# Pre-norm transformer layer: causal rotary attention plus trigonometric amplitude feed-forward

A Trainium2 kernel in Tile, and a series of changes to it. Each change is traced through the code, then its result is given.

The kernel walks 16 units of 512 rows, four per batch entry, and inside each unit four quads of four heads. For a quad, `scores` forms transposed score tiles in PSUM, the scalar engine takes their exponential, and `values` accumulates the weighted values and row sums in `av`; the row maximum enters as a seventeenth row of each head's slot in `qts`, computed one quad ahead by `max_steps`. Between these calls the loop issues slices of `mine`: output projection and feed-forward of the previous unit, and normalization, QKV projection and rotary embedding of the next. Score and QKV tiles share three two-bank "sc" slots, `av` has one bank, and all other PSUM tiles share one "m" bank. The scheduler derives semaphores from the written order of reads and writes, and a slot passes on once the readers of its earlier tile are done.

## The reference

~~~python
import numpy as np
import jax
import jax.numpy as jnp
def _softmax(x, axis=-1):
    return jax.nn.softmax(x, axis=axis)
def _gelu(x):
    return jax.nn.gelu(x, approximate=True)
def _silu(x):
    return jax.nn.silu(x)
def _sigmoid(x):
    return jax.nn.sigmoid(x)
def _layernorm(x, axis=-1, eps=1e-05):
    m = jnp.mean(x, axis=axis, keepdims=True)
    v = jnp.var(x, axis=axis, keepdims=True)
    return (x - m) / jnp.sqrt(v + eps)
def _scatter_add(tgt, idx, src, axis=0):
    return tgt.at[idx].add(src)
def _segment_sum(src, seg, n):
    return jax.ops.segment_sum(src, seg, n)
kernel_name = 'mk_seq_preln_d1_jaxref_r4_1837bf'
def setup_inputs(seed: int=0):
    np.random.seed(seed)
    _w = jnp.asarray
    def _L0_attn_setup():
        import jax, jax.numpy as jnp
        import numpy as np
        MAX_WAVELENGTH = 10000.0
        NEG_INF = -1000000000.0
        def apply_rope(x):
            S, D = (x.shape[1], x.shape[-1])
            inv_freq = 1.0 / MAX_WAVELENGTH ** (jnp.arange(0, D, 2, dtype=jnp.float32) / D)
            t = jnp.arange(S, dtype=jnp.float32)[:, None] * inv_freq[None, :]
            emb = jnp.concatenate([t, t], axis=-1)
            cos = jnp.cos(emb)[None, :, None, :].astype(x.dtype)
            sin = jnp.sin(emb)[None, :, None, :].astype(x.dtype)
            x1, x2 = jnp.split(x, 2, axis=-1)
            rotated = jnp.concatenate([-x2, x1], axis=-1)
            return x * cos + rotated * sin
        key = jax.random.key(seed)
        k1, k2, k3 = jax.random.split(key, 3)
        B, S, dim = (2, 512, 256)
        x = jax.random.normal(k1, (B, S, dim), dtype=jnp.float32)
        w_qkv = jax.random.normal(k2, (dim, 3 * dim), dtype=jnp.float32) * dim ** (-0.5)
        w_proj = jax.random.normal(k3, (dim, dim), dtype=jnp.float32) * dim ** (-0.5)
        b_proj = jnp.zeros((dim,), dtype=jnp.float32)
        return {'x': x, 'w_qkv': w_qkv, 'w_proj': w_proj, 'b_proj': b_proj}
    _L0_attn_in = _L0_attn_setup()
    def _L0_ffn_setup():
        import jax, jax.numpy as jnp
        import numpy as np
        INPUT_SIZE = 256
        OUTPUT_SIZE = 256
        key = jax.random.key(seed)
        kx, kt, kp, ktn, kpn = jax.random.split(key, 5)
        x = jax.random.normal(kx, (8, 512, INPUT_SIZE), dtype=jnp.float32)
        theta = jax.random.normal(kt, (INPUT_SIZE, OUTPUT_SIZE), dtype=jnp.float32) * 0.02
        phi = jax.random.normal(kp, (INPUT_SIZE, OUTPUT_SIZE), dtype=jnp.float32) * 0.02
        theta_noise = jax.random.normal(ktn, (INPUT_SIZE, OUTPUT_SIZE), dtype=jnp.float32) * 0.01
        phi_noise = jax.random.normal(kpn, (INPUT_SIZE, OUTPUT_SIZE), dtype=jnp.float32) * 0.01
        return {'x': x, 'theta': theta, 'phi': phi, 'theta_noise': theta_noise, 'phi_noise': phi_noise}
    _L0_ffn_in = _L0_ffn_setup()
    _d = {'L0_attn_x': _L0_attn_in['x'], 'L0_attn_w_qkv': _L0_attn_in['w_qkv'], 'L0_attn_w_proj': _L0_attn_in['w_proj'], 'L0_attn_b_proj': _L0_attn_in['b_proj'], 'L0_ffn_theta': _L0_ffn_in['theta'], 'L0_ffn_phi': _L0_ffn_in['phi'], 'L0_ffn_theta_noise': _L0_ffn_in['theta_noise'], 'L0_ffn_phi_noise': _L0_ffn_in['phi_noise']}
    _x0 = _d['L0_attn_x']
    _d['L0_attn_x'] = jax.random.normal(jax.random.fold_in(jax.random.key(seed), 1), (4, 2048, 256), dtype=_x0.dtype)
    del _x0
    return _d
def reference(L0_attn_x, L0_attn_w_qkv, L0_attn_w_proj, L0_attn_b_proj, L0_ffn_theta, L0_ffn_phi, L0_ffn_theta_noise, L0_ffn_phi_noise):
    def _L0_attn_ref(x, w_qkv, w_proj, b_proj):
        import jax, jax.numpy as jnp
        import numpy as np
        MAX_WAVELENGTH = 10000.0
        NEG_INF = -1000000000.0
        def apply_rope(x):
            S, D = (x.shape[1], x.shape[-1])
            inv_freq = 1.0 / MAX_WAVELENGTH ** (jnp.arange(0, D, 2, dtype=jnp.float32) / D)
            t = jnp.arange(S, dtype=jnp.float32)[:, None] * inv_freq[None, :]
            emb = jnp.concatenate([t, t], axis=-1)
            cos = jnp.cos(emb)[None, :, None, :].astype(x.dtype)
            sin = jnp.sin(emb)[None, :, None, :].astype(x.dtype)
            x1, x2 = jnp.split(x, 2, axis=-1)
            rotated = jnp.concatenate([-x2, x1], axis=-1)
            return x * cos + rotated * sin
        B, S, dim = x.shape
        heads = 16
        head_dim = dim // heads
        scale = head_dim ** (-0.5)
        qkv = x @ w_qkv
        qkv = qkv.reshape(B, S, 3, heads, head_dim)
        Q, K, V = (qkv[:, :, 0], qkv[:, :, 1], qkv[:, :, 2])
        Q = apply_rope(Q)
        K = apply_rope(K)
        attn = jnp.einsum('bqhd,bkhd->bhqk', Q, K) * scale
        causal = jnp.tril(jnp.ones((S, S), dtype=bool))[None, None]
        attn = jnp.where(causal, attn, jnp.asarray(NEG_INF, attn.dtype))
        attn = jax.nn.softmax(attn, axis=-1)
        out = jnp.einsum('bhqk,bkhd->bqhd', attn, V).reshape(B, S, dim)
        return out @ w_proj + b_proj
    def _L0_ffn_ref(x, theta, phi, theta_noise, phi_noise):
        import jax, jax.numpy as jnp
        import numpy as np
        INPUT_SIZE = 256
        OUTPUT_SIZE = 256
        real = jnp.einsum('bti,io->bto', x, jnp.cos(theta + theta_noise))
        imag = jnp.einsum('bti,io->bto', x, jnp.sin(phi + phi_noise))
        return jnp.sqrt(real * real + imag * imag)
    x = L0_attn_x
    x = x + _L0_attn_ref(_layernorm(x, axis=-1), L0_attn_w_qkv, L0_attn_w_proj, L0_attn_b_proj)
    x = x + _L0_ffn_ref(_layernorm(x, axis=-1), L0_ffn_theta, L0_ffn_phi, L0_ffn_theta_noise, L0_ffn_phi_noise)
    return x
_drawn_inputs = setup_inputs
def setup_inputs(seed=0):
    import zlib
    import numpy as np
    out = dict(_drawn_inputs(seed))
    spreads = {'L0_attn_b_proj': (0.0, 0.1)}
    factors = {'L0_ffn_theta': 8.0, 'L0_ffn_theta_noise': 8.0}
    for name, (base, spread) in spreads.items():
        noise = np.random.default_rng([zlib.crc32(name.encode()), seed]).standard_normal(out[name].shape)
        drawn = base * np.exp(spread * noise) if base else spread * noise
        out[name] = jnp.asarray(drawn.astype(out[name].dtype))
    for name, factor in factors.items():
        out[name] = (out[name] * factor).astype(out[name].dtype)
    return out
~~~

## The kernel

This version passes the check below.

~~~python
import math
from contextlib import ExitStack
import concourse.bass as bass
import concourse.tile as tile
from concourse import mybir
from concourse.masks import make_identity
from concourse._compat import with_exitstack
F32 = mybir.dt.float32
AF = mybir.ActivationFunctionType
ALU = mybir.AluOpType
AX = mybir.AxisListType
P = 128
QB = 512
RT = QB // P
HEADS = 16
HD = 16
SLOT = 32
NQUAD = HEADS // 4
EPS = 1e-5
NEG_INF = -1.0e9
TWO_PI_1 = 6.28125
TWO_PI_2 = 0.0019340515136718750
TWO_PI_3 = 2.0 * math.pi - TWO_PI_1 - TWO_PI_2
ROUND = 12582912.0
SIN_MAX = 3.1415925
@with_exitstack
def tile_preln_layer(
    ctx: ExitStack,
    tc: tile.TileContext,
    x: bass.AP,
    w_qkv: bass.AP,
    w_proj: bass.AP,
    b_proj: bass.AP,
    theta: bass.AP,
    phi: bass.AP,
    theta_noise: bass.AP,
    phi_noise: bass.AP,
    rope_cos: bass.AP,
    rope_sin: bass.AP,
    out: bass.AP,
):
    nc = tc.nc
    B, S, DIM = x.shape
    NB = S // QB
    NC = DIM // P
    SCALE = HD ** -0.5
    PSUM = bass.MemoryType.PSUM
    const = ctx.enter_context(tc.tile_pool(name="const", bufs=1))
    kv = ctx.enter_context(tc.tile_pool(name="kv", bufs=NB + 1))
    blk = ctx.enter_context(tc.tile_pool(name="blk", bufs=2))
    work = ctx.enter_context(tc.tile_pool(name="work", bufs=2))
    probs = ctx.enter_context(tc.tile_pool(name="probs", bufs=4))
    ps_sc = ctx.enter_context(tc.tile_pool(name="ps_sc", bufs=3, space=PSUM))
    ps_av = ctx.enter_context(tc.tile_pool(name="ps_av", bufs=1, space=PSUM))
    ps_m = ctx.enter_context(tc.tile_pool(name="ps_m", bufs=1, space=PSUM))
    units = [(b, qb) for b in range(B) for qb in range(NB)]
    NU = len(units)
    def rows(t, u):
        b, qb = units[u]
        return t[b, qb * QB : (qb + 1) * QB, :].rearrange("(r p) d -> p r d", p=P)
    xs, xst, qts, kts, vs, atts, ys, yst, amps, rstds = ({} for _ in range(10))
    def load_x(u):
        xs[u] = blk.tile([P, RT, DIM], F32, tag="x", name=f"x_{u}", bufs=4)
        nc.sync.dma_start(out=xs[u], in_=rows(x, u))
    load_x(0)
    ident = const.tile([P, P], F32, name="ident")
    make_identity(nc, ident)
    eps_t = const.tile([P, 1], F32, name="eps_t")
    nc.gpsimd.memset(eps_t, EPS)
    bound = const.tile([P, P], F32, name="bound")
    nc.gpsimd.memset(bound, 3.0e38)
    nc.gpsimd.affine_select(
        out=bound,
        in_=bound,
        compare_op=ALU.is_ge,
        fill=NEG_INF / SCALE,
        base=0,
        pattern=[[-1, P]],
        channel_multiplier=1,
    )
    wqkv_sb = const.tile([P, NC, 3 * DIM], F32, name="wqkv_sb")
    nc.scalar.dma_start(out=wqkv_sb, in_=w_qkv.rearrange("(c p) n -> p c n", p=P))
    cos_sb = const.tile([P, S // P, HD], F32, name="cos_sb")
    nc.scalar.dma_start(out=cos_sb, in_=rope_cos.rearrange("(t p) d -> p t d", p=P))
    sin_sb = const.tile([P, S // P, HD], F32, name="sin_sb")
    nc.scalar.dma_start(out=sin_sb, in_=rope_sin.rearrange("(t p) d -> p t d", p=P))
    wproj_sb = const.tile([P, NC, DIM], F32, name="wproj_sb")
    nc.scalar.dma_start(out=wproj_sb, in_=w_proj.rearrange("(c p) n -> p c n", p=P))
    bias_sb = const.tile([P, DIM], F32, name="bias_sb")
    nc.scalar.dma_start(out=bias_sb, in_=b_proj.partition_broadcast(P))
    qks = []
    for i in range(2):
        t = const.tile([P, 2 * HEADS, SLOT], F32, name=f"qk_{i}")
        nc.gpsimd.memset(t, 0.0)
        nc.gpsimd.memset(t[:, HEADS:, HD : HD + 1], -1.0)
        qks.append(t)
    maxs = []
    for i in range(2):
        t = const.tile([P, RT * 4, SLOT], F32, name=f"rowmax_{i}")
        nc.gpsimd.memset(t, 0.0)
        maxs.append(t)
    trig = const.tile([P, NC, 2 * DIM], F32, name="trig")
    def make_trig():
        for i, (a, n) in enumerate(((theta, theta_noise), (phi, phi_noise))):
            ang = work.tile([P, NC, DIM], F32, tag="t2", name=f"ang_{i}")
            noise = work.tile([P, NC, DIM], F32, tag="sq", name=f"noise_{i}")
            turns = work.tile([P, NC, DIM], F32, tag="t1", name=f"turns_{i}")
            nc.scalar.dma_start(out=ang, in_=a.rearrange("(c p) n -> p c n", p=P))
            nc.scalar.dma_start(out=noise, in_=n.rearrange("(c p) n -> p c n", p=P))
            nc.vector.tensor_add(ang, ang, noise)
            nc.vector.tensor_scalar(
                turns, ang, 1.0 / (2.0 * math.pi), 0.25 if i == 0 else 0.0, ALU.mult, ALU.add
            )
            nc.vector.tensor_scalar(turns, turns, ROUND, None, ALU.add)
            nc.vector.tensor_scalar(turns, turns, ROUND, None, ALU.subtract)
            for part in (TWO_PI_1, TWO_PI_2, TWO_PI_3):
                nc.vector.scalar_tensor_tensor(ang, turns, -part, ang, ALU.mult, ALU.add)
            if i == 0:
                nc.vector.tensor_scalar(ang, ang, math.pi / 2.0, None, ALU.add)
            nc.vector.tensor_scalar(ang, ang, SIN_MAX, -SIN_MAX, ALU.min, ALU.max)
            nc.scalar.activation(trig[:, :, i * DIM : (i + 1) * DIM], ang, AF.Sin)
    def moments(src, dst, r):
        st = work.tile([P, nc.vector.BN_STATS_DIM], F32, tag="st", name="st")
        nc.vector.bn_stats(st, src[:, r, :])
        nc.vector.bn_aggr(dst[:, r, :], st)
    def x_moments(u):
        xst[u] = work.tile([P, RT, 2], F32, tag="xst", name=f"xst_{u}")
        for r in range(RT):
            moments(xs[u], xst[u], r)
    def rstd(key, st):
        sd = work.tile([P, RT], F32, tag="sd", name=f"sd_{key}")
        nc.scalar.activation(sd, st[:, :, 1], AF.Sqrt, bias=eps_t)
        rstds[key] = work.tile([P, RT], F32, tag=f"rstd{key[0]}", name=f"rstd_{key}")
        nc.vector.reciprocal(rstds[key], sd)
    def normalized_T(key, src, st, r):
        xn = work.tile([P, DIM], F32, tag="xn", name=f"xn_{key}_{r}")
        nc.vector.tensor_scalar(
            xn, src[:, r, :], st[:, r, 0:1], rstds[key][:, r : r + 1], ALU.subtract, ALU.mult
        )
        return transposed(xn, f"{key}_{r}")
    def transposed(src, name):
        pt = ps_m.tile([P, NC, P], F32, tag="m", name=f"pt_{name}")
        for c in range(NC):
            nc.tensor.transpose(pt[:, c, :], src[:, c * P : (c + 1) * P], ident)
        dst = work.tile([P, NC, P], F32, tag="srcT", name=f"srcT_{name}")
        nc.scalar.copy(dst, pt)
        return dst
    def project_steps(u, r):
        b, qb = units[u]
        tt = qb * RT + r
        got = {}
        def start():
            if r == 0:
                qts[u] = blk.tile([P, NQUAD, QB], F32, tag="qt", name=f"qt_{u}")
                kts[u] = kv.tile([P, NQUAD, QB], F32, tag="kt", name=f"kt_{u}")
                vs[u] = kv.tile([P, RT, HEADS, SLOT], F32, tag="v", name=f"v_{u}")
                nc.gpsimd.memset(vs[u][:, :, :, HD:SLOT], 1.0)
            got["xT"] = normalized_T(("x", u), xs[u], xst[u], r)
        def qkv():
            pq = ps_sc.tile([P, 2, 512], F32, tag="sc", name=f"pq_{u}_{r}")
            for lo, hi, o in ((0, 2 * DIM, pq[:, 0, :]), (2 * DIM, 3 * DIM, pq[:, 1, 0:DIM])):
                for c in range(NC):
                    nc.tensor.matmul(
                        o,
                        lhsT=got["xT"][:, c, :],
                        rhs=wqkv_sb[:, c, lo:hi],
                        start=(c == 0),
                        stop=(c == NC - 1),
                    )
            qk_in = pq[:, 0, :].rearrange("p (h d) -> p h d", d=HD)
            half = HD // 2
            t1 = work.tile([P, 2 * HEADS, HD], F32, tag="t1", name=f"t1_{u}_{r}")
            t2 = work.tile([P, 2 * HEADS, HD], F32, tag="t2", name=f"t2_{u}_{r}")
            cs = cos_sb[:, tt, :].unsqueeze(1).to_broadcast([P, 2 * HEADS, HD])
            sn = sin_sb[:, tt, :].unsqueeze(1).to_broadcast([P, 2 * HEADS, HD])
            nc.vector.tensor_tensor(t1, qk_in, cs, ALU.mult)
            nc.vector.tensor_tensor(
                t2[:, :, 0:half], qk_in[:, :, half:HD], sn[:, :, 0:half], ALU.mult
            )
            nc.vector.tensor_tensor(
                t2[:, :, half:HD], qk_in[:, :, 0:half], sn[:, :, half:HD], ALU.mult
            )
            nc.scalar.copy(
                vs[u][:, r, :, 0:HD], pq[:, 1, 0:DIM].rearrange("p (h d) -> p h d", d=HD)
            )
            nc.gpsimd.tensor_tensor(qks[r % 2][:, :, 0:HD], t1, t2, ALU.add)
        def lay(which):
            src = qks[r % 2][:, which * HEADS : (which + 1) * HEADS, :]
            pt = ps_m.tile([P, NQUAD, P], F32, tag="m", name=f"pqk_{u}_{r}_{which}")
            for g in range(NQUAD):
                nc.tensor.transpose(
                    pt[:, g, :], src[:, 4 * g : 4 * g + 4, :].rearrange("p h d -> p (h d)"), ident
                )
            dst = (qts if which == 0 else kts)[u][:, :, r * P : (r + 1) * P]
            if which == 0:
                nc.scalar.copy(dst, pt)
            else:
                nc.vector.tensor_copy(dst, pt)
        def end():
            if r == RT - 1:
                nc.gpsimd.tensor_tensor(
                    xs[u], xs[u], bias_sb.unsqueeze(1).to_broadcast([P, RT, DIM]), ALU.add
                )
        def lay_k():
            lay(1)
            end()
        return [start, qkv, lambda: lay(0), lay_k]
    def out_proj_steps(u, r):
        got = {}
        def start():
            if r == 0:
                ys[u] = blk.tile([P, RT, DIM], F32, tag="y", name=f"y_{u}")
                yst[u] = work.tile([P, RT, 2], F32, tag="yst", name=f"yst_{u}")
            got["aT"] = transposed(atts[u][:, r, :], f"att_{u}_{r}")
        def product():
            po = ps_m.tile([P, DIM], F32, tag="m", name=f"po_{u}_{r}")
            for c in range(NC):
                nc.tensor.matmul(
                    po,
                    lhsT=got["aT"][:, c, :],
                    rhs=wproj_sb[:, c, :],
                    start=(c == 0),
                    stop=(c == NC - 1),
                )
            nc.vector.tensor_tensor(ys[u][:, r, :], po, xs[u][:, r, :], ALU.add)
            moments(ys[u], yst[u], r)
        return [start, product]
    def ffn_steps(u, r):
        got = {}
        def start():
            if r == 0:
                amps[u] = blk.tile([P, RT, DIM], F32, tag="amp", name=f"amp_{u}")
            got["yT"] = normalized_T(("y", u), ys[u], yst[u], r)
        def product():
            pf = ps_m.tile([P, 2 * DIM], F32, tag="m", name=f"pf_{u}_{r}")
            for c in range(NC):
                nc.tensor.matmul(
                    pf,
                    lhsT=got["yT"][:, c, :],
                    rhs=trig[:, c, :],
                    start=(c == 0),
                    stop=(c == NC - 1),
                )
            sq = work.tile([P, 2 * DIM], F32, tag="sq", name=f"sq_{u}_{r}")
            nc.scalar.activation(sq, pf, AF.Square)
            nc.gpsimd.tensor_tensor(amps[u][:, r, :], sq[:, 0:DIM], sq[:, DIM:], ALU.add)
        return [start, product]
    def finish(u):
        nc.scalar.activation(amps[u], amps[u], AF.Sqrt)
        nc.gpsimd.tensor_tensor(amps[u], amps[u], ys[u], ALU.add)
        nc.sync.dma_start(out=rows(out, u), in_=amps[u])
    def other_steps(done, ahead):
        steps = []
        if done is not None:
            for r in range(RT):
                steps += out_proj_steps(done, r)
        if ahead is not None:
            steps.append(lambda: x_moments(ahead))
        def roots():
            if ahead is not None:
                rstd(("x", ahead), xst[ahead])
            if done is not None:
                rstd(("y", done), yst[done])
        steps.append(roots)
        if ahead is not None:
            for r in range(RT):
                steps += project_steps(ahead, r)
        if done is not None:
            for r in range(RT):
                steps += ffn_steps(done, r)
            steps.append(lambda: finish(done))
        return steps
    def max_steps(n):
        u, g = divmod(n, NQUAD)
        b, qb = units[u]
        pmax = work.tile([P, RT, 4, NB], F32, tag="pmax", name=f"pmax_{n}")
        steps = []
        def step(r, c):
            w = QB if c < qb else (r + 1) * P
            kt = kts[u - qb + c]
            tiles = []
            for pair in range(2):
                sc = ps_sc.tile([P, 2, 512], F32, tag="sc", name=f"sm_{n}_{r}_{c}_{pair}")
                for j in range(2):
                    lo = SLOT * (2 * pair + j)
                    nc.tensor.matmul(
                        sc[:, j, 0:w],
                        lhsT=qts[u][lo : lo + HD, g, r * P : (r + 1) * P],
                        rhs=kt[lo : lo + HD, g, 0:w],
                        start=True,
                        stop=True,
                    )
                tiles.append(sc)
            for pair, sc in enumerate(tiles):
                if c == qb:
                    tri = sc[:, :, r * P : (r + 1) * P]
                    nc.vector.tensor_tensor(
                        tri, tri, bound.unsqueeze(1).to_broadcast([P, 2, P]), ALU.min
                    )
                nc.vector.tensor_reduce(
                    pmax[:, r, 2 * pair : 2 * pair + 2, c], sc[:, :, 0:w], AX.X, ALU.max
                )
        for r in range(RT):
            for c in range(qb + 1):
                steps.append(lambda r=r, c=c: step(r, c))
        def gather():
            m = maxs[n % 2]
            flat = pmax.rearrange("p r h c -> p (r h) c")
            if qb == 0:
                nc.vector.tensor_copy(m[:, :, HD], flat[:, :, 0])
            else:
                nc.vector.tensor_reduce(m[:, :, HD], flat[:, :, 0 : qb + 1], AX.X, ALU.max)
        def join():
            pm = ps_m.tile([P, QB], F32, tag="m", name=f"pm_{n}")
            for r in range(RT):
                nc.tensor.transpose(
                    pm[:, r * P : (r + 1) * P],
                    maxs[n % 2][:, 4 * r : 4 * r + 4, :].rearrange("p h d -> p (h d)"),
                    ident,
                )
            nc.vector.tensor_tensor(qts[u][:, g, :], qts[u][:, g, :], pm, ALU.add)
        return steps, gather, join
    class Attend:
        def __init__(self, n):
            self.n = n
            self.u, self.g = divmod(n, NQUAD)
            self.qb = units[self.u][1]
            self.tiles = [(c, k) for c in range(self.qb + 1) for k in range(RT)]
            self.count = len(self.tiles)
            self.av = None
            self.p = {}
        def scores(self, t):
            c, k = self.tiles[t]
            off = k * P if c == self.qb else 0
            kt = kts[self.u - self.qb + c]
            tiles = []
            for pair in range(2):
                sc = ps_sc.tile([P, 2, 512], F32, tag="sc", name=f"sc_{self.n}_{t}_{pair}")
                for j in range(2):
                    lo = SLOT * (2 * pair + j)
                    nc.tensor.matmul(
                        sc[:, j, off:QB],
                        lhsT=kt[lo : lo + HD + 1, self.g, k * P : (k + 1) * P],
                        rhs=qts[self.u][lo : lo + HD + 1, self.g, off:QB],
                        start=True,
                        stop=True,
                    )
                tiles.append(sc)
            prs = []
            for pair, sc in enumerate(tiles):
                pr = probs.tile([P, 2, QB], F32, tag="pr", name=f"pr_{self.n}_{t}_{pair}")
                nc.scalar.activation(pr[:, :, off:QB], sc[:, :, off:QB], AF.Exp, scale=SCALE)
                if c == self.qb:
                    tri = pr[:, :, off : off + P]
                    nc.gpsimd.affine_select(
                        out=tri,
                        in_=tri,
                        compare_op=ALU.is_ge,
                        fill=0.0,
                        base=0,
                        pattern=[[0, 2], [1, P]],
                        channel_multiplier=-1,
                    )
                prs.append(pr)
            self.p[t] = (prs, off)
        def values(self, t):
            c, k = self.tiles[t]
            prs, off = self.p.pop(t)
            if self.av is None:
                self.av = ps_av.tile([P, QB], F32, tag="av", name=f"av_{self.n}")
            for h in range(4):
                nc.tensor.matmul(
                    self.av[SLOT * h : SLOT * (h + 1), off:QB],
                    lhsT=vs[self.u - self.qb + c][:, k, 4 * self.g + h, :],
                    rhs=prs[h // 2][:, h % 2, off:QB],
                    start=(t == 0),
                    stop=(t == len(self.tiles) - 1),
                )
        def take(self):
            self.avs = work.tile([P, QB], F32, tag="avs", name=f"avs_{self.n}")
            nc.scalar.copy(self.avs, self.av)
        def normalize(self):
            u, g = self.u, self.g
            if g == 0:
                atts[u] = blk.tile([P, RT, DIM], F32, tag="att", name=f"att_{u}")
            pt = ps_m.tile([P, RT, 4, SLOT], F32, tag="m", name=f"pa_{self.n}")
            for r in range(RT):
                nc.tensor.transpose(
                    pt[:, r, :, :].rearrange("p h d -> p (h d)"),
                    self.avs[:, r * P : (r + 1) * P],
                    ident,
                )
            rs = work.tile([P, RT, 4], F32, tag="rs", name=f"rs_{self.n}")
            nc.vector.reciprocal(rs, pt[:, :, :, HD])
            dst = atts[u][:, :, g * 4 * HD : (g + 1) * 4 * HD]
            nc.vector.tensor_tensor(
                dst.rearrange("p r (h d) -> p r h d", d=HD),
                pt[:, :, :, 0:HD],
                rs.unsqueeze(3).to_broadcast([P, RT, 4, HD]),
                ALU.mult,
            )
    for s in other_steps(None, 0):
        s()
    for u in range(1, min(3, NU)):
        load_x(u)
    make_trig()
    steps, gather, join = max_steps(0)
    for s in steps:
        s()
    gather()
    join()
    N = NU * NQUAD
    late = None
    for u in range(NU):
        other = other_steps(u - 1 if u > 0 else None, u + 1 if u + 1 < NU else None)
        per_quad = -(-len(other) // (NQUAD - 1))
        for g in range(NQUAD):
            n = u * NQUAD + g
            at = Attend(n)
            mine = other[g * per_quad : (g + 1) * per_quad]
            steps, gather, join = max_steps(n + 1) if n + 1 < N else ([], None, None)
            last = max(1, (at.count * 7) // 8)
            n_max = n_other = 0
            for i in range(at.count):
                at.scores(i)
                while n_max < len(steps) and n_max * last < (i + 1) * len(steps):
                    steps[n_max]()
                    n_max += 1
                if gather is not None and n_max == len(steps):
                    gather()
                    gather = None
                if i > 0:
                    at.values(i - 1)
                if i == 1 and late is not None:
                    late.normalize()
                    late = None
                while i > 0 and n_other < len(mine) and n_other * at.count < (i + 1) * len(mine):
                    mine[n_other]()
                    n_other += 1
            if join is not None:
                join()
            at.values(at.count - 1)
            at.take()
            late = at
        if u + 3 < NU:
            load_x(u + 3)
    late.normalize()
    for s in other_steps(NU - 1, None):
        s()
_INS = [
    "L0_attn_x",
    "L0_attn_w_qkv",
    "L0_attn_w_proj",
    "L0_attn_b_proj",
    "L0_ffn_theta",
    "L0_ffn_phi",
    "L0_ffn_theta_noise",
    "L0_ffn_phi_noise",
]
_OUTS = [((4, 2048, 256), "float32")]
def _rope_tables(seq, dim):
    import numpy as np
    inv = np.float32(1.0) / np.power(
        np.float32(10000.0), np.arange(0, dim, 2, dtype=np.float32) / np.float32(dim)
    ).astype(np.float32)
    ang = np.arange(seq, dtype=np.float32)[:, None] * inv[None, :]
    cos, sin = np.cos(ang).astype(np.float32), np.sin(ang).astype(np.float32)
    return np.concatenate([cos, cos], -1), np.concatenate([-sin, sin], -1)
def kernel(**inputs):
    import numpy as _np
    import concourse.bacc as _bacc
    import concourse.tile as _tile
    from concourse import mybir as _mybir
    from concourse.bass_utils import run_bass_kernel_spmd as _run
    nc = _bacc.Bacc("TRN2", target_bir_lowering=False, num_devices=1)
    given = {name: _np.ascontiguousarray(inputs[name]) for name in _INS}
    given["rope_cos"], given["rope_sin"] = _rope_tables(given["L0_attn_x"].shape[1], HD)
    arrays, args = {}, []
    for name, a in given.items():
        arrays[f"in_{name}_dram"] = a
        args.append(
            nc.dram_tensor(
                f"in_{name}_dram", a.shape, _mybir.dt.from_np(a.dtype), kind="ExternalInput"
            ).ap()
        )
    for i, (shape, dtype) in enumerate(_OUTS):
        dt = _mybir.dt.from_np(_np.dtype(dtype))
        args.append(nc.dram_tensor(f"out_{i}_dram", shape, dt, kind="ExternalOutput").ap())
    with _tile.TileContext(nc) as tc:
        tile_preln_layer(tc, *args)
    r = _run(nc, [arrays], core_ids=[0])
    return r.results[0]["out_0_dram"]
~~~

## The check

Each version is built for the chip and then run in the instruction-level simulator with its race detector on. The run must end, and the outputs must be finite and agree with the reference within bounds. A version can fail by a data race (a PSUM bank conflict among them), a semaphore race, a deadlock, NaN or inf, wrong values, a read of memory that it has not written, or a refusal by the build. The simulator fills memory that was never written with NaN and refuses most reads of bytes that still belong to an earlier tile. Tile gives a tile its slot at its first write; tiles of one tag take their slots in the order in which the code first writes them, while other ready work may be reordered; a deadlock over slots is found when the kernel is built.

## Change 1, to the kernel above

~~~diff
--- before.py
+++ after.py
@@ -434,7 +434,7 @@
                 if i == 1 and late is not None:
                     late.normalize()
                     late = None
-                while i > 0 and n_other < len(mine) and n_other * at.count < (i + 1) * len(mine):
+                while n_other < len(mine) and n_other * at.count < (i + 1) * len(mine):
                     mine[n_other]()
                     n_other += 1
             if join is not None:
~~~

The change drops the `i > 0` condition from the loop that issues `mine`, so those steps may also be issued in the pass with `i` equal to 0. Two things are to be checked: whether `late.normalize()` has written every column of `atts[u - 1]` before `out_proj_steps` transposes it, and whether the single `ps_m` slot of tag "m" is free for each tile in the new order.

On entering quad 0 of unit 1, `late` is the `Attend` object of unit 0's quad 3, and its `normalize` is the only writer of columns 192 to 255 of `atts[0]`. That call stands under `if i == 1 and late is not None`. Here `mine` has 12 of 35 steps and `at.count` is 8, so with `i` equal to 0 the test `n_other * at.count < (i + 1) * len(mine)` holds for `n_other` 0 and 1.

The first step issued, `start` with `r` equal to 0, calls `transposed(atts[u][:, r, :], f"att_{u}_{r}")`. Its `c` equal to 1 transpose turns columns 192 to 255 into partitions 64 to 127 of `pt[:, 1, :]`. No earlier instruction wrote them, and the later write can only be ordered behind this read. Unit 0 is the first holder of its "att" slot, so the bytes are NaN fill.

The "m" slot is free in turn: `nc.scalar.copy(dst, pt)` reads `pt` before `po` is written, and `po` is read before `pa`. The unwritten columns decide: a quarter of `pt` is NaN.

Verdict: it produces NaN or inf.

Result: the version produced NaN or inf.

~~~text
NonfiniteError: pt_att_0_0_1037 has 8192 nan elements, 25%
~~~

## Change 2, to the kernel above

~~~diff
--- before.py
+++ after.py
@@ -275,34 +275,31 @@
         b, qb = units[u]
         pmax = work.tile([P, RT, 4, NB], F32, tag="pmax", name=f"pmax_{n}")
         steps = []
-        def step(r, c):
+        def step(r, c, pair):
             w = QB if c < qb else (r + 1) * P
             kt = kts[u - qb + c]
-            tiles = []
-            for pair in range(2):
-                sc = ps_sc.tile([P, 2, 512], F32, tag="sc", name=f"sm_{n}_{r}_{c}_{pair}")
-                for j in range(2):
-                    lo = SLOT * (2 * pair + j)
-                    nc.tensor.matmul(
-                        sc[:, j, 0:w],
-                        lhsT=qts[u][lo : lo + HD, g, r * P : (r + 1) * P],
-                        rhs=kt[lo : lo + HD, g, 0:w],
-                        start=True,
-                        stop=True,
-                    )
-                tiles.append(sc)
-            for pair, sc in enumerate(tiles):
-                if c == qb:
-                    tri = sc[:, :, r * P : (r + 1) * P]
-                    nc.vector.tensor_tensor(
-                        tri, tri, bound.unsqueeze(1).to_broadcast([P, 2, P]), ALU.min
-                    )
-                nc.vector.tensor_reduce(
-                    pmax[:, r, 2 * pair : 2 * pair + 2, c], sc[:, :, 0:w], AX.X, ALU.max
-                )
+            sc = ps_sc.tile([P, 2, 512], F32, tag="sc", name=f"sm_{n}_{r}_{c}_{pair}")
+            for j in range(2):
+                lo = SLOT * (2 * pair + j)
+                nc.tensor.matmul(
+                    sc[:, j, 0:w],
+                    lhsT=qts[u][lo : lo + HD, g, r * P : (r + 1) * P],
+                    rhs=kt[lo : lo + HD, g, 0:w],
+                    start=True,
+                    stop=True,
+                )
+            if c == qb:
+                tri = sc[:, :, r * P : (r + 1) * P]
+                nc.vector.tensor_tensor(
+                    tri, tri, bound.unsqueeze(1).to_broadcast([P, 2, P]), ALU.min
+                )
+            nc.vector.tensor_reduce(
+                pmax[:, r, 2 * pair : 2 * pair + 2, c], sc[:, :, 0:w], AX.X, ALU.max
+            )
         for r in range(RT):
             for c in range(qb + 1):
-                steps.append(lambda r=r, c=c: step(r, c))
+                for pair in range(2):
+                    steps.append(lambda r=r, c=c, pair=pair: step(r, c, pair))
         def gather():
             m = maxs[n % 2]
             flat = pmax.rearrange("p r h c -> p (r h) c")
~~~

The change splits each step of `max_steps` into one step per pair of heads, each holding one `sc` tile and reducing it before the next pair's matmuls are written. Two things are to be checked: whether every column of `pmax` that `gather` reads is written before it is called, and whether the three `ps_sc` slots can always pass on in the order of first writes.

The loops over `r`, `c` and `pair` append 8 * (qb + 1) steps, each ending in a `tensor_reduce` into `pmax[:, r, 2 * pair : 2 * pair + 2, c]`. Together they fill 16 head rows in columns 0 to `qb`, exactly what `gather` reads. `at.count` is 4, 8, 12 or 16, so `last` is 3, 7, 10 or 14. At `i` equal to `last - 1` the test `n_max * last < (i + 1) * len(steps)` holds until every step is issued, and `n_max == len(steps)` holds only once all are issued. The opening quad calls all its steps before `gather()`. Every column is written first.

In a step, two matmuls write one `sc` tile, and its `tensor_reduce` is written before the next "sc" tile. `qkv` likewise reads all of `pq` itself. `scores` holds most, two tiles before its exponentials, under the three slots.

Those readers wait only on earlier code. An exponential takes a `pr` slot freed by `values` two key tiles back, and `pmax` takes one freed by the `gather` two quads back. No circle can close.

Verdict: it passes the check.

Result: the version passed the check.

## Change 3, to the kernel above

~~~diff
--- before.py
+++ after.py
@@ -151,7 +151,7 @@
         got = {}
         def start():
             if r == 0:
-                qts[u] = blk.tile([P, NQUAD, QB], F32, tag="qt", name=f"qt_{u}")
+                qts[u] = blk.tile([P, NQUAD, QB], F32, tag="qt", name=f"qt_{u}", bufs=3)
                 kts[u] = kv.tile([P, NQUAD, QB], F32, tag="kt", name=f"kt_{u}")
                 vs[u] = kv.tile([P, RT, HEADS, SLOT], F32, tag="v", name=f"v_{u}")
                 nc.gpsimd.memset(vs[u][:, :, :, HD:SLOT], 1.0)
~~~

The change gives tag "qt" in pool `blk` three slots in place of two, leaving the tiles' shape and their uses as they were. Two things are to be checked: whether all pools together still fit the usable SBUF bytes of a partition, and whether every reader of `qts[u]` is done before a later unit's tile takes its slot.

Tag "qt" holds tiles of 4 * 512 * 4 bytes, 8 KiB per partition, so three slots take 24 KiB. Pool `const` needs 28 KiB besides `eps_t`. Pool `kv` has five slots each of 8 KiB for "kt" and "v", 80 KiB. Pool `blk` now needs 16 for "x", 24 for "qt" and 8 each for "y", "amp" and "att", 64 KiB.

Pool `work` needs 4 KiB each for "t1", "t2", "sq" and "avs", 2 each for "xn" and "srcT" and 0.5 for "pmax", 20.5 KiB before its smallest tags. These four come to 192.5 KiB. The Trainium skill's page "SBUF — State Buffer" puts the usable bytes at about 208 KiB, 224 less 16 of descriptor scratch. Under 15.5 KiB is left, while `probs`, opened last of the SBUF pools, needs four slots of 2 * 512 * 4 bytes, 16 KiB.

The slot's readers are in order: `qts[u]` is last read in unit `u`, and with three slots its bytes pass to unit `u + 3`, projected during unit `u + 2`. The bytes decide: the request for `probs` cannot be met.

Verdict: the build refuses it.

Result: the version was refused by the build.

~~~text
ValueError: Not enough space for pool "probs" with 16 kb per partition, max_allocated=0 in MemoryType.SB. There was 14.8125 kb per partition left
  Pool allocated at kernel.py:52
  line 490, in kernel: tile_preln_layer(tc, *args)
~~~

## Change 4, to the kernel above

~~~diff
--- before.py
+++ after.py
@@ -326,53 +326,51 @@
             self.u, self.g = divmod(n, NQUAD)
             self.qb = units[self.u][1]
             self.tiles = [(c, k) for c in range(self.qb + 1) for k in range(RT)]
-            self.count = len(self.tiles)
+            self.count = 2 * len(self.tiles)
             self.av = None
             self.p = {}
-        def scores(self, t):
+        def scores(self, i):
+            t, pair = divmod(i, 2)
             c, k = self.tiles[t]
+            first = self.u - self.qb
             off = k * P if c == self.qb else 0
-            kt = kts[self.u - self.qb + c]
-            tiles = []
-            for pair in range(2):
-                sc = ps_sc.tile([P, 2, 512], F32, tag="sc", name=f"sc_{self.n}_{t}_{pair}")
-                for j in range(2):
-                    lo = SLOT * (2 * pair + j)
-                    nc.tensor.matmul(
-                        sc[:, j, off:QB],
-                        lhsT=kt[lo : lo + HD + 1, self.g, k * P : (k + 1) * P],
-                        rhs=qts[self.u][lo : lo + HD + 1, self.g, off:QB],
-                        start=True,
-                        stop=True,
-                    )
-                tiles.append(sc)
-            prs = []
-            for pair, sc in enumerate(tiles):
-                pr = probs.tile([P, 2, QB], F32, tag="pr", name=f"pr_{self.n}_{t}_{pair}")
-                nc.scalar.activation(pr[:, :, off:QB], sc[:, :, off:QB], AF.Exp, scale=SCALE)
-                if c == self.qb:
-                    tri = pr[:, :, off : off + P]
-                    nc.gpsimd.affine_select(
-                        out=tri,
-                        in_=tri,
-                        compare_op=ALU.is_ge,
-                        fill=0.0,
-                        base=0,
-                        pattern=[[0, 2], [1, P]],
-                        channel_multiplier=-1,
-                    )
-                prs.append(pr)
-            self.p[t] = (prs, off)
-        def values(self, t):
+            kt = kts[first + c]
+            sc = ps_sc.tile([P, 2, 512], F32, tag="sc", name=f"sc_{self.n}_{i}")
+            for j in range(2):
+                lo = SLOT * (2 * pair + j)
+                nc.tensor.matmul(
+                    sc[:, j, off:QB],
+                    lhsT=kt[lo : lo + HD + 1, self.g, k * P : (k + 1) * P],
+                    rhs=qts[self.u][lo : lo + HD + 1, self.g, off:QB],
+                    start=True,
+                    stop=True,
+                )
+            pr = probs.tile([P, 2, QB], F32, tag="pr", name=f"pr_{self.n}_{i}")
+            nc.scalar.activation(pr[:, :, off:QB], sc[:, :, off:QB], AF.Exp, scale=SCALE)
+            if c == self.qb:
+                tri = pr[:, :, off : off + P]
+                nc.gpsimd.affine_select(
+                    out=tri,
+                    in_=tri,
+                    compare_op=ALU.is_ge,
+                    fill=0.0,
+                    base=0,
+                    pattern=[[0, 2], [1, P]],
+                    channel_multiplier=-1,
+                )
+            self.p[i] = (pr, off)
+        def values(self, i):
+            t, pair = divmod(i, 2)
             c, k = self.tiles[t]
-            prs, off = self.p.pop(t)
+            pr, off = self.p.pop(i)
             if self.av is None:
                 self.av = ps_av.tile([P, QB], F32, tag="av", name=f"av_{self.n}")
-            for h in range(4):
+            for j in range(2):
+                h = 2 * pair + j
                 nc.tensor.matmul(
                     self.av[SLOT * h : SLOT * (h + 1), off:QB],
                     lhsT=vs[self.u - self.qb + c][:, k, 4 * self.g + h, :],
-                    rhs=prs[h // 2][:, h % 2, off:QB],
+                    rhs=pr[:, j, off:QB],
                     start=(t == 0),
                     stop=(t == len(self.tiles) - 1),
                 )
~~~

The change makes `scores` and `values` handle one pair of heads per call and doubles `self.count`, so the attention loop advances by half a key tile. Two things are to be checked: whether `start=(t == 0)` opens each head's group in `av` without disturbing another head's sum, and whether `late.normalize()` at `i == 1` still precedes every step that reads `atts`.

Head `h` writes `self.av[SLOT * h : SLOT * (h + 1), off:QB]`, 32 partitions starting at 32 * h. The Trainium skill's page "PSUM — Partial Sum Buffer" says that a first matmul clears the written-bits of its bank only in the 32-partition quadrants it writes. `divmod(i, 2)` gives `t` equal to 0 for `i` 0, heads 0 and 1, and for `i` 1, heads 2 and 3, so each quadrant is opened exactly once. `off` is 0 at `t` 0, hence all 512 columns are opened, and later key tiles add. Heads 2 and 3 opening after heads 0 and 1 leaves the latter's bits alone.

`at.count` is now 8, 16, 24 or 32. In the pass with `i` equal to 1 the code writes `at.values(i - 1)`, then `late.normalize()`, then the loop over `mine`, whose guard `i > 0` keeps it out of the pass before. The `avs` that `normalize` transposes was copied by `take` at the end of the preceding quad. All 256 columns of `atts[u - 1]` are therefore written ahead of the first `out_proj_steps` transpose.

Verdict: it passes the check.

Result: the version passed the check.

## Change 5, on top of change 4

~~~diff
--- before.py
+++ after.py
@@ -275,34 +275,31 @@
         b, qb = units[u]
         pmax = work.tile([P, RT, 4, NB], F32, tag="pmax", name=f"pmax_{n}")
         steps = []
-        def step(r, c):
+        def step(r, c, pair):
             w = QB if c < qb else (r + 1) * P
             kt = kts[u - qb + c]
-            tiles = []
-            for pair in range(2):
-                sc = ps_sc.tile([P, 2, 512], F32, tag="sc", name=f"sm_{n}_{r}_{c}_{pair}")
-                for j in range(2):
-                    lo = SLOT * (2 * pair + j)
-                    nc.tensor.matmul(
-                        sc[:, j, 0:w],
-                        lhsT=qts[u][lo : lo + HD, g, r * P : (r + 1) * P],
-                        rhs=kt[lo : lo + HD, g, 0:w],
-                        start=True,
-                        stop=True,
-                    )
-                tiles.append(sc)
-            for pair, sc in enumerate(tiles):
-                if c == qb:
-                    tri = sc[:, :, r * P : (r + 1) * P]
-                    nc.vector.tensor_tensor(
-                        tri, tri, bound.unsqueeze(1).to_broadcast([P, 2, P]), ALU.min
-                    )
-                nc.vector.tensor_reduce(
-                    pmax[:, r, 2 * pair : 2 * pair + 2, c], sc[:, :, 0:w], AX.X, ALU.max
-                )
+            sc = ps_sc.tile([P, 2, 512], F32, tag="sc", name=f"sm_{n}_{r}_{c}_{pair}")
+            for j in range(2):
+                lo = SLOT * (2 * pair + j)
+                nc.tensor.matmul(
+                    sc[:, j, 0:w],
+                    lhsT=qts[u][lo : lo + HD, g, r * P : (r + 1) * P],
+                    rhs=kt[lo : lo + HD, g, 0:w],
+                    start=True,
+                    stop=True,
+                )
+            if c == qb:
+                tri = sc[:, :, r * P : (r + 1) * P]
+                nc.vector.tensor_tensor(
+                    tri, tri, bound.unsqueeze(1).to_broadcast([P, 2, P]), ALU.min
+                )
+            nc.vector.tensor_reduce(
+                pmax[:, r, 2 * pair : 2 * pair + 2, c], sc[:, :, 0:w], AX.X, ALU.max
+            )
         for r in range(RT):
             for c in range(qb + 1):
-                steps.append(lambda r=r, c=c: step(r, c))
+                for pair in range(2):
+                    steps.append(lambda r=r, c=c, pair=pair: step(r, c, pair))
         def gather():
             m = maxs[n % 2]
             flat = pmax.rearrange("p r h c -> p (r h) c")
@@ -432,7 +429,7 @@
                 if i == 1 and late is not None:
                     late.normalize()
                     late = None
-                while i > 0 and n_other < len(mine) and n_other * at.count < (i + 1) * len(mine):
+                while i > 1 and n_other < len(mine) and n_other * at.count < (i + 1) * len(mine):
                     mine[n_other]()
                     n_other += 1
             if join is not None:
~~~

The change splits each step of `max_steps` into one per pair of heads and lets the `mine` steps begin only once `i` exceeds 1. Two things are to be checked: whether all of `mine` is issued within its quad so that later readers find `qts` and `kts` written, and whether `gather` runs only after every `pmax` column it reads is written.

`other` has 35 steps in a middle unit and 18 in the first and last, so `per_quad` is 12 or 6 and quads 0 to 2 hold them all. `at.count` is 8, 16, 24 or 32, so every quad has passes with `i > 1`. In the final pass the test becomes `n_other * at.count < at.count * len(mine)`, which holds until all of `mine` is issued. The first readers of `qts[u + 1]` and `kts[u + 1]` are the `max_steps` issued in quad 3, after those slices. Reads of `atts[u - 1]` also follow `late.normalize()`, called at `i == 1`.

`max_steps` appends one step per `r`, `c` and `pair`, 8 * (qb + 1) in all, each reducing into two head rows of one `pmax` column. `gather` reads 16 rows by `qb + 1` columns, the same set. `last` is 7, 14, 21 or 28, below `at.count`; by the pass with `i` equal to `last - 1` the loop has issued every step, and only `n_max == len(steps)` lets `gather` in. It reads only written columns, and `join()` comes after the loop.

Verdict: it passes the check.

Result: the version passed the check.

## Change 6, to the kernel above

~~~diff
--- before.py
+++ after.py
@@ -102,7 +102,7 @@
     trig = const.tile([P, NC, 2 * DIM], F32, name="trig")
     def make_trig():
         for i, (a, n) in enumerate(((theta, theta_noise), (phi, phi_noise))):
-            ang = work.tile([P, NC, DIM], F32, tag="t2", name=f"ang_{i}")
+            ang = work.tile([P, NC, DIM], F32, tag="big", name=f"ang_{i}")
             noise = work.tile([P, NC, DIM], F32, tag="sq", name=f"noise_{i}")
             turns = work.tile([P, NC, DIM], F32, tag="t1", name=f"turns_{i}")
             nc.scalar.dma_start(out=ang, in_=a.rearrange("(c p) n -> p c n", p=P))
~~~

The change moves the `ang` tiles of `make_trig` from tag "t2" of pool `work` to a new tag "big", which gets slots of its own. Two things are to be checked: whether the added slots leave the pools within the usable SBUF bytes of a partition, and whether `ang`, `noise` and `turns` still get their slots in an order that cannot deadlock.

The two `ang` tiles are 2 * 256 * 4 bytes, so "big" adds two slots of 2 KiB to `work`. Tag "t2" still holds the rotary tiles of 32 * 16 * 4 bytes and keeps its 2 KiB slots. The sums are 28 KiB for `const`, 80 for `kv`, 56 for `blk`, 24.5 for `work` and 16 for `probs`, 204.5 KiB. The remaining tiles, `eps_t` and seven small tags in two slots each, stay under 2 KiB at 128 bytes a slot. That is below the roughly 208 KiB usable that the Trainium skill's page "SBUF — State Buffer" gives.

`ang_0` and `ang_1` are the only tiles of "big" and find both slots empty. `noise_0` and `noise_1` are the first two of "sq", so neither waits; the `sq` tiles of `ffn_steps` follow the `tensor_add` that reads the noise. `turns_0` and `turns_1` take "t1" slots last held by unit 0's rotary tiles, whose reader `nc.gpsimd.tensor_tensor(qks[r % 2][:, :, 0:HD], t1, t2, ALU.add)` was written before `make_trig()`. Each wait points backwards, so none can close a circle.

Verdict: it passes the check.

Result: the version passed the check.

## Change 7, on top of change 5

~~~diff
--- before.py
+++ after.py
@@ -429,7 +429,7 @@
                 if i == 1 and late is not None:
                     late.normalize()
                     late = None
-                while i > 1 and n_other < len(mine) and n_other * at.count < (i + 1) * len(mine):
+                while i > 0 and n_other < len(mine) and n_other * at.count < (i + 1) * len(mine):
                     mine[n_other]()
                     n_other += 1
             if join is not None:
~~~

The change lets the `mine` steps be issued from `i` equal to 1 instead of 2, in the version whose loop counts pairs of heads. Two things are to be checked: whether `late.normalize()` has written the last quad of `atts[u - 1]` before `out_proj_steps` reads it, and whether the one "m" slot of `ps_m` is released between the tiles now written in that pass.

In the pass with `i` equal to 1 the body writes `at.scores(1)`, any due `max_steps`, `at.values(0)`, `late.normalize()` and then the loop over `mine`. In quad 0, `late` is quad 3 of unit `u - 1`, and `normalize` writes columns 192 to 255 of `atts[u - 1]`; quads 0 to 2 were written at the same point of the three quads before. The guard `i > 0` bars the pass with `i` equal to 0. The first transpose in `out_proj_steps` is therefore written after all 256 columns and depends on them.

With 12 steps in `mine` and `at.count` 8, this pass issues at most three, which in quad 0 are `start`, `product` and `start`. Their "m" tiles follow `pa` in the order `pt`, `po`, `pt`. `pa` is last read by the multiply into `atts`, `pt` by `nc.scalar.copy(dst, pt)` and `po` by the add into `ys`, each written before the next tile's first write. Before `pa` the holder is `pm`, read inside `join`. Each release depends on earlier code alone, so one slot serves them in turn.

Verdict: it passes the check.

Result: the version passed the check.
